# Ordering of the accumulator in the vector engine's final expert-combine loop

A Trainium2 kernel in raw Bass, reviewed for correctness before it was run.

## The reference

~~~python
import numpy as np
import jax
import jax.numpy as jnp
def _softmax(x, axis=-1):
    return jax.nn.softmax(x, axis=axis)
def _gelu(x):
    return jax.nn.gelu(x, approximate=True)
def _silu(x):
    return jax.nn.silu(x)
def _sigmoid(x):
    return jax.nn.sigmoid(x)
def _layernorm(x, axis=-1, eps=1e-05):
    m = jnp.mean(x, axis=axis, keepdims=True)
    v = jnp.var(x, axis=axis, keepdims=True)
    return (x - m) / jnp.sqrt(v + eps)
def _scatter_add(tgt, idx, src, axis=0):
    return tgt.at[idx].add(src)
def _segment_sum(src, seg, n):
    return jax.ops.segment_sum(src, seg, n)
kernel_name = 'mk_early_fusion_d1_tok_img512_r4_22b54b'
def setup_inputs(seed: int=0):
    np.random.seed(seed)
    _w = jnp.asarray
    def _rec_inputs():
        import jax
        import jax.numpy as jnp
        _rk = jax.random.key(seed)
        x = -0.000356955 + 1 * jax.random.normal(jax.random.fold_in(_rk, 1), (8, 3, 112, 112), jnp.float32)
        txt = -0.000284838 + 0.576988 * jax.random.normal(jax.random.fold_in(_rk, 2), (8, 128, 128), jnp.float32)
        return (x, txt)
    x, txt = _rec_inputs()
    def _L0_tok_setup():
        import jax, jax.numpy as jnp
        import numpy as np
        IMG = 112
        P = 16
        C = 3
        D = 128
        DC = 8
        DS = 4
        NH = IMG // P
        NPATCH = NH * NH
        PDIM = C * P * P
        BATCH = 32
        EPS = 1e-05
        key = jax.random.key(seed)
        ks = jax.random.split(key, 10)
        def lin(k, fan_in, shape):
            bound = 1.0 / np.sqrt(fan_in)
            return jax.random.uniform(k, shape, jnp.float32, -bound, bound)
        return {'images': jax.random.normal(ks[0], (BATCH, C, IMG, IMG), jnp.float32), 'W_patch': lin(ks[1], PDIM, (PDIM, D)), 'b_patch': jnp.zeros((D,), jnp.float32), 'pos_embed': jax.random.normal(ks[2], (1, NPATCH, D), jnp.float32) * 0.02, 'W_coord': lin(ks[3], D, (D, DC)), 'b_coord': jnp.zeros((DC,), jnp.float32), 'W_spinor': lin(ks[4], D, (D, DS)), 'b_spinor': jnp.zeros((DS,), jnp.float32), 'W_embed': lin(ks[5], DC, (DC, D)), 'b_embed': jnp.zeros((D,), jnp.float32), 'ln_gamma': jnp.ones((D,), jnp.float32), 'ln_beta': jnp.zeros((D,), jnp.float32), 'W_out': lin(ks[6], D, (D, D)), 'b_out': jnp.zeros((D,), jnp.float32)}
    _L0_tok_all = _L0_tok_setup()
    _L0_tok_in = {k: v for k, v in _L0_tok_all.items() if k in ('W_patch', 'b_patch', 'pos_embed', 'W_coord', 'b_coord', 'W_spinor', 'b_spinor', 'W_embed', 'b_embed', 'ln_gamma', 'ln_beta', 'W_out', 'b_out')}
    del _L0_tok_all
    def _L0_attn_setup():
        import jax, jax.numpy as jnp
        import numpy as np
        import math
        D_MODEL = 128
        NUM_HEADS = 8
        LN_EPS = 1e-05
        key = jax.random.key(seed)
        ks = jax.random.split(key, 8)
        B, L, D = (2, 512, D_MODEL)
        x = jax.random.normal(ks[0], (B, L, D), dtype=jnp.float32)
        s = 0.02
        return {'x': x, 'W_qkv': jax.random.normal(ks[1], (D, 3 * D), dtype=jnp.float32) * s, 'b_qkv': jnp.zeros((3 * D,), dtype=jnp.float32), 'W_out': jax.random.normal(ks[2], (D, D), dtype=jnp.float32) * s, 'b_out': jnp.zeros((D,), dtype=jnp.float32), 'decay_logits': jnp.zeros((NUM_HEADS,), dtype=jnp.float32), 'ln_g': jnp.ones((D,), dtype=jnp.float32), 'ln_b': jnp.zeros((D,), dtype=jnp.float32)}
    _L0_attn_all = _L0_attn_setup()
    _L0_attn_in = {k: v for k, v in _L0_attn_all.items() if k in ('W_qkv', 'b_qkv', 'W_out', 'b_out', 'decay_logits', 'ln_g', 'ln_b')}
    del _L0_attn_all
    def _L0_ffn_setup():
        import jax, jax.numpy as jnp
        import numpy as np
        B, S, D = (32, 128, 128)
        E, H, O, K = (8, 512, 128, 2)
        key = jax.random.key(seed)
        ks = jax.random.split(key, 5)
        sc = lambda k, shape, scale: jax.random.normal(k, shape, jnp.float32) * scale
        return {'x': sc(ks[0], (B, S, D), 1.0), 'attn_w': sc(ks[1], (D, 1), 0.05), 'attn_b': jnp.zeros((1,), jnp.float32), 'gate_w': sc(ks[2], (D, E), 0.05), 'gate_b': jnp.zeros((E,), jnp.float32), 'w1': sc(ks[3], (E, D, H), 0.02), 'b1': jnp.zeros((E, H), jnp.float32), 'w2': sc(ks[4], (E, H, O), 0.02), 'b2': jnp.zeros((E, O), jnp.float32)}
    _L0_ffn_all = _L0_ffn_setup()
    _L0_ffn_in = {k: v for k, v in _L0_ffn_all.items() if k in ('attn_w', 'attn_b', 'gate_w', 'gate_b', 'w1', 'b1', 'w2', 'b2')}
    del _L0_ffn_all
    return {'x': x, 'txt': txt, 'L0_tok_W_patch': _L0_tok_in['W_patch'], 'L0_tok_b_patch': _L0_tok_in['b_patch'], 'L0_tok_pos_embed': _L0_tok_in['pos_embed'], 'L0_tok_W_coord': _L0_tok_in['W_coord'], 'L0_tok_b_coord': _L0_tok_in['b_coord'], 'L0_tok_W_spinor': _L0_tok_in['W_spinor'], 'L0_tok_b_spinor': _L0_tok_in['b_spinor'], 'L0_tok_W_embed': _L0_tok_in['W_embed'], 'L0_tok_b_embed': _L0_tok_in['b_embed'], 'L0_tok_ln_gamma': _L0_tok_in['ln_gamma'], 'L0_tok_ln_beta': _L0_tok_in['ln_beta'], 'L0_tok_W_out': _L0_tok_in['W_out'], 'L0_tok_b_out': _L0_tok_in['b_out'], 'L0_attn_W_qkv': _L0_attn_in['W_qkv'], 'L0_attn_b_qkv': _L0_attn_in['b_qkv'], 'L0_attn_W_out': _L0_attn_in['W_out'], 'L0_attn_b_out': _L0_attn_in['b_out'], 'L0_attn_decay_logits': _L0_attn_in['decay_logits'], 'L0_attn_ln_g': _L0_attn_in['ln_g'], 'L0_attn_ln_b': _L0_attn_in['ln_b'], 'L0_ffn_attn_w': _L0_ffn_in['attn_w'], 'L0_ffn_attn_b': _L0_ffn_in['attn_b'], 'L0_ffn_gate_w': _L0_ffn_in['gate_w'], 'L0_ffn_gate_b': _L0_ffn_in['gate_b'], 'L0_ffn_w1': _L0_ffn_in['w1'], 'L0_ffn_b1': _L0_ffn_in['b1'], 'L0_ffn_w2': _L0_ffn_in['w2'], 'L0_ffn_b2': _L0_ffn_in['b2']}
def reference(x, txt, L0_tok_W_patch, L0_tok_b_patch, L0_tok_pos_embed, L0_tok_W_coord, L0_tok_b_coord, L0_tok_W_spinor, L0_tok_b_spinor, L0_tok_W_embed, L0_tok_b_embed, L0_tok_ln_gamma, L0_tok_ln_beta, L0_tok_W_out, L0_tok_b_out, L0_attn_W_qkv, L0_attn_b_qkv, L0_attn_W_out, L0_attn_b_out, L0_attn_decay_logits, L0_attn_ln_g, L0_attn_ln_b, L0_ffn_attn_w, L0_ffn_attn_b, L0_ffn_gate_w, L0_ffn_gate_b, L0_ffn_w1, L0_ffn_b1, L0_ffn_w2, L0_ffn_b2):
    import jax
    import jax.numpy as jnp
    def _L0_tok_ref(images, W_patch, b_patch, pos_embed, W_coord, b_coord, W_spinor, b_spinor, W_embed, b_embed, ln_gamma, ln_beta, W_out, b_out):
        import jax, jax.numpy as jnp
        import numpy as np
        IMG = 112
        P = 16
        C = 3
        D = 128
        DC = 8
        DS = 4
        NH = IMG // P
        NPATCH = NH * NH
        PDIM = C * P * P
        BATCH = 32
        EPS = 1e-05
        B = images.shape[0]
        patches = images.reshape(B, C, NH, P, NH, P)
        patches = patches.transpose(0, 2, 4, 1, 3, 5).reshape(B, NPATCH, PDIM)
        x = patches @ W_patch + b_patch + pos_embed
        coords = x @ W_coord + b_coord
        spinor = x @ W_spinor + b_spinor
        K0 = jnp.sum(spinor * spinor, axis=-1)
        x_manifold = coords @ W_embed + b_embed
        x_enh = x_manifold * K0[..., None] + x
        mu = jnp.mean(x_enh, axis=-1, keepdims=True)
        var = jnp.mean(jnp.square(x_enh - mu), axis=-1, keepdims=True)
        x_norm = (x_enh - mu) * jax.lax.rsqrt(var + EPS) * ln_gamma + ln_beta
        return x_norm @ W_out + b_out
    def _L0_attn_ref(x, W_qkv, b_qkv, W_out, b_out, decay_logits, ln_g, ln_b):
        import jax, jax.numpy as jnp
        import numpy as np
        import math
        D_MODEL = 128
        NUM_HEADS = 8
        LN_EPS = 1e-05
        B, L, D = x.shape
        H = NUM_HEADS
        E = D // H
        qkv = x @ W_qkv + b_qkv
        q, k, v = jnp.split(qkv, 3, axis=-1)
        q = q.reshape(B, L, H, E)
        k = k.reshape(B, L, H, E)
        v = v.reshape(B, L, H, E)
        q = (jax.nn.elu(q) + 1.0) / math.sqrt(E)
        k = jax.nn.elu(k) + 1.0
        lam = 0.99 + 0.01 * jax.nn.sigmoid(decay_logits)
        lam = lam.reshape(1, 1, H, 1)
        idx = jnp.arange(L, dtype=jnp.float32).reshape(1, L, 1, 1)
        decay_k = lam ** (-idx)
        decay_q = lam ** idx
        k_d = k * decay_k
        kv = jnp.einsum('blhe,blhf->blhef', k_d, v)
        mem = jnp.cumsum(kv, axis=1)
        k_sum = jnp.cumsum(k_d, axis=1)
        q_d = q * decay_q
        num = jnp.einsum('blhe,blhef->blhf', q_d, mem)
        den = jnp.einsum('blhe,blhe->blh', q_d, k_sum)[..., None] + 1e-06
        out = (num / den).reshape(B, L, D)
        out = out @ W_out + b_out
        mu = jnp.mean(out, axis=-1, keepdims=True)
        var = jnp.var(out, axis=-1, keepdims=True)
        return (out - mu) / jnp.sqrt(var + LN_EPS) * ln_g + ln_b
    def _L0_ffn_ref(x, attn_w, attn_b, gate_w, gate_b, w1, b1, w2, b2):
        import jax, jax.numpy as jnp
        import numpy as np
        B, S, D = (32, 128, 128)
        E, H, O, K = (8, 512, 128, 2)
        scores = x @ attn_w + attn_b
        aw = jax.nn.softmax(scores, axis=1)
        pooled = jnp.sum(x * aw, axis=1)
        gates = jax.nn.softmax(pooled @ gate_w + gate_b, axis=-1)
        _, idx = jax.lax.top_k(gates, K)
        mask = jnp.sum(jax.nn.one_hot(idx, E, dtype=gates.dtype), axis=-2)
        g = gates * mask
        g = g / (jnp.sum(g, axis=-1, keepdims=True) + 1e-09)
        h = jax.nn.gelu(jnp.einsum('bsd,edh->ebsh', x, w1) + b1[:, None, None, :], approximate=False)
        eo = jax.nn.gelu(jnp.einsum('ebsh,eho->ebso', h, w2) + b2[:, None, None, :], approximate=False)
        return jnp.einsum('ebso,be->bso', eo, g)
    h = _L0_tok_ref(x, L0_tok_W_patch, L0_tok_b_patch, L0_tok_pos_embed, L0_tok_W_coord, L0_tok_b_coord, L0_tok_W_spinor, L0_tok_b_spinor, L0_tok_W_embed, L0_tok_b_embed, L0_tok_ln_gamma, L0_tok_ln_beta, L0_tok_W_out, L0_tok_b_out)
    h = jnp.concatenate([h, txt], axis=1)
    h = h + _L0_attn_ref(_layernorm(h, axis=-1), L0_attn_W_qkv, L0_attn_b_qkv, L0_attn_W_out, L0_attn_b_out, L0_attn_decay_logits, L0_attn_ln_g, L0_attn_ln_b)
    h = h + _L0_ffn_ref(_layernorm(h, axis=-1), L0_ffn_attn_w, L0_ffn_attn_b, L0_ffn_gate_w, L0_ffn_gate_b, L0_ffn_w1, L0_ffn_b1, L0_ffn_w2, L0_ffn_b2)
    return h
_drawn_inputs = setup_inputs
def setup_inputs(seed=0):
    import zlib
    import numpy as np
    out = dict(_drawn_inputs(seed))
    spreads = {'L0_tok_b_patch': (0.0, 0.1),
     'L0_tok_b_coord': (0.0, 0.281),
     'L0_tok_b_spinor': (0.0, 0.347),
     'L0_tok_b_embed': (0.0, 0.1),
     'L0_tok_ln_gamma': (1.0, 0.2),
     'L0_tok_ln_beta': (0.0, 0.1),
     'L0_tok_b_out': (0.0, 0.1),
     'L0_attn_b_qkv': (0.0, 0.1),
     'L0_attn_b_out': (0.0, 0.1),
     'L0_attn_decay_logits': (0.0, 0.8),
     'L0_attn_ln_g': (1.0, 0.2),
     'L0_attn_ln_b': (0.0, 0.1),
     'L0_ffn_gate_b': (0.0, 0.8),
     'L0_ffn_b1': (0.0, 0.8),
     'L0_ffn_b2': (0.0, 0.1)}
    factors = {'L0_tok_pos_embed': 5.663, 'L0_ffn_attn_w': 6.902, 'L0_ffn_w1': 3.426, 'L0_ffn_w2': 3.215}
    for name, (base, spread) in spreads.items():
        noise = np.random.default_rng([zlib.crc32(name.encode()), seed]).standard_normal(out[name].shape)
        drawn = base * np.exp(spread * noise) if base else spread * noise
        out[name] = jnp.asarray(drawn.astype(out[name].dtype))
    for name, factor in factors.items():
        out[name] = (out[name] * factor).astype(out[name].dtype)
    return out
~~~

## The kernel before

This version failed with a data race:

~~~text
RaceCondition: Single-core race (core 0)
WRITE(acc) without proper synchronization with prior op READ(acc) which is DVE instruction #185, but this WRITE is only synchronized with DVE instructions through #184.
Prior Instruction I-1384 : DVE TensorScalarPtr out=[dt.float32@k_elu_set:R[DVE_tmp_1382][[1416, 128], [1, 177]]] in=[dt.float32@eo1_set:[[177, 128], [1, 177]], dt.float32@gate_all_set:R[DVE_tmp_1387][[16, 128], [1, 1]], dt.float32@acc_set:[[177, 128], [1, 177]]] op0=AluOpType.mult reverse0=False op1=AluOpType.add reverse1=False apply_transpose=False is_tensor_scalar_addr=False is_scalar_tensor_tensor=True is_tensor_tensor_scan=False negate_second_output=False  update:S[acc_ready]++1
Current Instruction I-1367 : DVE TensorScalarPtr out=[dt.float32@acc_set:[[177, 128], [1, 177]]] in=[dt.float32@eo0_set:[[177, 128], [1, 177]], dt.float32@gate_all_set:R[DVE_tmp_1370][[16, 128], [1, 1]], dt.float32@q_dec_set:R[DVE_tmp_1376][[1416, 128], [1, 177]]] op0=AluOpType.mult reverse0=False op1=AluOpType.add reverse1=False apply_transpose=False is_tensor_scalar_addr=False is_scalar_tensor_tensor=True is_tensor_tensor_scan=False negate_second_output=False  update:S[acc_ready]++1
~~~

~~~python
from contextlib import ExitStack
import numpy as np
import concourse.bass as bass
from concourse import mybir
F32 = mybir.dt.float32
I32 = mybir.dt.int32
U32 = mybir.dt.uint32
ALU = mybir.AluOpType
ACT = mybir.ActivationFunctionType
AX_X = mybir.AxisListType.X
BATCH, CHANNELS, IMAGE, PATCH = 8, 3, 112, 16
GRID = IMAGE // PATCH
PATCHES = GRID * GRID
PATCH_DIM = CHANNELS * PATCH * PATCH
PATCH_CHUNKS = PATCH_DIM // 128
TEXT = 128
D = 128
COORDS, SPINOR = 8, 4
SPINOR_AT = 32
SEQ = PATCHES + TEXT
COLS = BATCH * SEQ
TOK_COLS = BATCH * PATCHES
HEADS = 8
HEAD = D // HEADS
EXPERTS, HIDDEN, TOP = 8, 512, 2
HID_CHUNKS = HIDDEN // 128
EPS = 1e-5
PER = 2
GROUPS = BATCH // PER
GC = PER * SEQ
BANK = 512
LO = 128
HI = SEQ - LO
UNITS = BATCH * TOP
MATS = [("coord_spinor", D), ("embed", D), ("tok_out", D), ("qkv", 3 * D), ("attn_out", D), ("gate", EXPERTS),
        ("bias_v", D), ("bias_gate", EXPERTS), ("pos", PATCHES),
        ("ones_mean", D), ("spinor_sum", D), ("block_ones", D), ("causal", LO), ("position", SEQ),
        ("diag", BATCH * TOP)]
VECS = ["b_patch", "b_coord_spinor", "b_embed", "tok_gamma", "tok_beta", "b_tok_out", "b_q", "b_k", "b_attn_out",
        "decay", "attn_gamma", "attn_beta", "pool_w", "pool_b"]
AT = {}
for _name, _n in MATS + [(_v, 1) for _v in VECS]:
    AT[_name] = (sum(n for _, n in AT.values()), _n)
PARAM_COLS = sum(n for _, n in AT.values())
W1_AT, W2_AT, B1_AT, B2_AT = 0, HIDDEN, 2 * HIDDEN, 2 * HIDDEN + HID_CHUNKS
EXPERT_COLS = B2_AT + 1
def build(nc, patches, text, w_patch, params, experts, out):
    ctx = ExitStack()
    with ctx:
        def sb(name, shape, dt=F32):
            return ctx.enter_context(nc.sbuf_tensor(name, shape, dt))
        def sem(name):
            return ctx.enter_context(nc.semaphore(name))
        prm = sb("prm", [128, PARAM_COLS])
        patch_in = sb("patch_in", [128, PATCH_CHUNKS, TOK_COLS])
        patch_w = sb("patch_w", [128, PATCH_CHUNKS, D])
        expert_w = sb("expert_w", [128, EXPERTS, EXPERT_COLS])
        x_tok = sb("x_tok", [128, TOK_COLS])
        coord_spin = sb("coord_spin", [128, TOK_COLS])
        manifold = patch_in[:, 0, :]
        x_enh = patch_in[:, 1, :]
        tok_c = patch_in[:, 2, :]
        tok_sq = patch_in[:, 3, :]
        tok_rstd = patch_in[:, 4, :]
        tok_n = patch_in[:, 5, :]
        h = sb("h", [128, COLS])
        h_beta = sb("h_beta", [128, COLS])
        centered = sb("centered", [128, COLS])
        squares = sb("squares", [128, COLS])
        rstd = sb("rstd", [128, COLS])
        xn = sb("xn", [128, COLS])
        q_exp = sb("q_exp", [128, COLS])
        q_pos = sb("q_pos", [128, COLS])
        q_elu = sb("q_elu", [128, COLS])
        k_exp = sb("k_exp", [128, COLS])
        k_pos = sb("k_pos", [128, COLS])
        k_elu = sb("k_elu", [128, COLS])
        q_dec = sb("q_dec", [128, COLS])
        k_dec = sb("k_dec", [128, COLS])
        k_sum = k_exp
        h1 = q_dec
        logvar = k_pos
        qk_sum = k_pos
        den = q_exp
        rden = q_pos
        att = q_elu
        q_heads = sb("q_heads", [128, HEADS, COLS])
        decay_q = sb("decay_q", [128, SEQ])
        decay_k = sb("decay_k", [128, SEQ])
        ones = sb("ones", [128, SEQ])
        lam = sb("lam", [128, 8])
        w_out_c = sb("w_out_c", [128, D])
        out_stat = sb("out_stat", [128, 4])
        pool_w128 = sb("pool_w128", [128, 128])
        eps_col = sb("eps_col", [128, 2])
        x_fix = [sb(f"x_fix{p}", [128, SEQ]) for p in range(2)]
        k_fix = [sb(f"k_fix{p}", [128, SEQ]) for p in range(2)]
        v_lo = [sb(f"v_lo{p}", [128, HEADS, 2 * HEAD]) for p in range(2)]
        v_hi = [sb(f"v_hi{p}", [128, HEADS, 2 * HEAD]) for p in range(2)]
        s_lo = [sb(f"s_lo{p}", [128, HEADS, SEQ]) for p in range(2)]
        s_hi = [sb(f"s_hi{p}", [HI, HEADS, HI]) for p in range(2)]
        attn_x = k_exp
        pool_exp = squares
        score_max = sb("score_max", [128, BATCH])
        score_shift = sb("score_shift", [128, BATCH])
        score_bias = sb("score_bias", [128, BATCH])
        exp_sum = sb("exp_sum", [128, BATCH])
        exp_rsum = sb("exp_rsum", [128, BATCH])
        pooled_raw = sb("pooled_raw", [128, BATCH])
        pooled = sb("pooled", [128, BATCH])
        scratch = sb("scratch", [128, SEQ])
        gl = sb("gl", [BATCH, 8, EXPERTS])
        gate_idx = sb("gate_idx", [BATCH, EXPERTS], U32)
        gate_cat = sb("gate_cat", [BATCH, 2, TOP])
        gate_rows = sb("gate_rows", [BATCH, 2, UNITS])
        gate_all = sb("gate_all", [128, UNITS])
        expert_of = sb("expert_of", [1, UNITS], I32)
        w_fix = [q_heads[:, k, 0:EXPERT_COLS] for k in range(4)]
        hid = [q_heads[:, 4 + k, 0:HID_CHUNKS * SEQ].rearrange("p (c l) -> p c l", c=HID_CHUNKS) for k in range(2)]
        eo = [sb(f"eo{k}", [128, SEQ]) for k in range(2)]
        acc = sb("acc", [128, SEQ])
        out_sb = k_elu
        ps = ctx.enter_context(nc.psum_tensor("ps", [128, 8 * BANK], F32))
        def P(name):
            at, n = AT[name]
            return prm[:, at:at + n]
        def bank(k, n=GC, rows=slice(0, 128), at=0):
            return ps[rows, k * BANK + at:k * BANK + at + n]
        def gbank(g, k=0):
            return ps[:, bass.ds(g * BANK + k * BANK, GC)]
        def gcols(t, g):
            return t[:, bass.ds(g * GC, GC)]
        def bcols(t, b):
            return t[:, bass.ds(b * SEQ, SEQ)]
        names = """patches_loaded params_loaded text_loaded experts_loaded
            embed_done x_ready coords_done coord_spin_ready manifold_done manifold_ready enh_mul enh_ready
            tok_mean_done tok_centered tok_squared tok_var_done tok_log tok_rstd_ready tok_mul tok_normed tok_out_done
            tok_in_h h_beta_ready
            ln1_mean_done ln1_centered ln1_squared ln1_var_done ln1_log ln1_rstd_ready ln1_normed
            ln3_mean_done ln3_centered ln3_squared ln3_var_done ln3_log ln3_rstd_ready ln3_normed
            out_done out_centered out_var_done out_log out_rstd_ready out_mul h1_ready
            setup_vec setup_act setup_pool w_out_c_ready bias_mean_done decay_ready
            q_done k_done q_exp_ready k_exp_ready k_pos_ready q_elu_ready k_elu_ready q_dec_ready k_dec_ready
            q_heads_loaded k_sum_ready qk_sum_ready den_done den_ready rden_ready
            fix_ready v_done v_ready lo_done lo_masked lo_copied hi_done hi_masked av_done att_ready
            score_done score_max_ready score_shift_ready score_bias_ready pool_exp_ready pooled_step pooled_ready
            gate_done gate_step gate_exp_ready gate_rows_ready gate_bcast_done gates_ready
            w_fixed up_done hid_ready down_done eo_ready acc_ready out_stored""".split()
        S = {n: sem(n) for n in names}
        def w(eng, name, value):
            eng.wait_ge(S[name], value)
        block = ctx.enter_context(nc.Block())
        @block.sync
        def _(sp):
            sp.dma_start(patch_w[:], w_patch).then_inc(S["patches_loaded"], 16)
            sp.dma_start(patch_in[:], patches).then_inc(S["patches_loaded"], 16)
            h_text = h[:, :].rearrange("p (b l) -> p b l", b=BATCH)[:, :, PATCHES:SEQ]
            sp.dma_start(h_text, text).then_inc(S["text_loaded"], 16)
            sp.dma_start(expert_w[:], experts).then_inc(S["experts_loaded"], 16)
            w(sp, "setup_pool", 1)
            with sp.Fori(0, GROUPS) as g:
                at = sp.snap(g * GC)
                w(sp, "q_dec_ready", g + 1)
                for hd in range(HEADS):
                    rows = slice(HEAD * hd, HEAD * hd + HEAD)
                    sp.dma_start(q_heads[rows, hd, bass.ds(at, GC)],
                                 q_dec[rows, bass.ds(at, GC)]).then_inc(S["q_heads_loaded"], 16)
            with sp.Fori(0, BATCH) as b:
                at = sp.snap(b * SEQ)
                added = sp.snap(b * TOP + TOP)
                w(sp, "acc_ready", added)
                sp.dma_start(out[:, bass.ds(at, SEQ)], out_sb[:, bass.ds(at, SEQ)]).then_inc(S["out_stored"], 16)
            w(sp, "out_stored", 16 * BATCH)
        @block.gpsimd
        def _(pool):
            nc.gpsimd.memset(q_heads[:], 0.0).then_inc(S["setup_pool"], 1)
            w(pool, "text_loaded", 16)
            w(pool, "tok_in_h", 1)
            w(pool, "params_loaded", 16)
            nc.gpsimd.tensor_scalar(h_beta[:], h[:], P("attn_beta"), None, ALU.add).then_inc(S["h_beta_ready"], 1)
            w(pool, "decay_ready", 3)
            with pool.Fori(0, GROUPS) as g:
                for src, dec, dst, got, made in ((q_elu, decay_q, q_dec, "q_elu_ready", "q_dec_ready"),
                                                 (k_elu, decay_k, k_dec, "k_elu_ready", "k_dec_ready")):
                    w(pool, got, g + 1)
                    nc.gpsimd.tensor_tensor(gcols(dst, g).rearrange("p (b l) -> p b l", b=PER),
                                            gcols(src, g).rearrange("p (b l) -> p b l", b=PER),
                                            dec[:, :].unsqueeze(1).to_broadcast([128, PER, SEQ]),
                                            ALU.mult).then_inc(S[made], 1)
            with pool.Fori(0, GROUPS) as g:
                w(pool, "k_sum_ready", (g + 1) * PER)
                nc.gpsimd.tensor_tensor(gcols(qk_sum, g), gcols(q_dec, g), gcols(k_sum, g),
                                        ALU.mult).then_inc(S["qk_sum_ready"], 1)
            def fix(b, p):
                nc.gpsimd.tensor_copy(x_fix[p][:], bcols(xn, b)).then_inc(S["fix_ready"], 1)
                nc.gpsimd.tensor_copy(k_fix[p][:], bcols(k_dec, b)).then_inc(S["fix_ready"], 1)
            w(pool, "ln1_normed", GROUPS)
            w(pool, "k_dec_ready", GROUPS)
            fix(0, 0)
            fix(1, 1)
            with pool.Fori(1, GROUPS) as i:
                for p in range(2):
                    w(pool, "hi_done", i * 2 + (p - 1))
                    fix(i * 2 + p, p)
            def fetch(u, k):
                e = pool.value_load(expert_of[0:1, bass.ds(u, 1)], min_val=0, max_val=EXPERTS - 1)
                nc.gpsimd.tensor_copy(
                    w_fix[k], expert_w[:, bass.ds(e, 1), :].rearrange("p a n -> p (a n)")
                ).then_inc(S["w_fixed"], 1)
            w(pool, "experts_loaded", 16)
            w(pool, "gates_ready", 2)
            for k in range(4):
                fetch(k, k)
            with pool.Fori(1, UNITS // 4) as i:
                for k in range(4):
                    w(pool, "eo_ready", i * 4 + (k - 3))
                    fetch(i * 4 + k, k)
        @block.scalar
        def _(act):
            nc.scalar.dma_start(prm[:], params).then_inc(S["params_loaded"], 16)
            nc.scalar.preload_act_table_set("natural_log_exp_and_others")
            w(act, "params_loaded", 16)
            nc.scalar.activation(lam[:, 0:1], P("decay"), ACT.Exp, scale=-1.0).then_inc(S["setup_act"], 1)
            w(act, "setup_vec", 7)
            nc.scalar.activation(lam[:, 4:5], lam[:, 3:4], ACT.Ln).then_inc(S["setup_act"], 1)
            w(act, "setup_act", 2)
            nc.scalar.mul(lam[:, 5:6], lam[:, 4:5], -1.0).then_inc(S["setup_act"], 1)
            w(act, "setup_act", 3)
            nc.scalar.activation(decay_q[:], P("position"), ACT.Exp, scale=lam[:, 4:5]).then_inc(S["decay_ready"], 1)
            nc.scalar.activation(decay_k[:], P("position"), ACT.Exp, scale=lam[:, 5:6]).then_inc(S["decay_ready"], 1)
            w(act, "coords_done", 1)
            nc.scalar.activation(coord_spin[0:COORDS, :], bank(1, TOK_COLS, slice(0, COORDS)), ACT.Identity,
                                 bias=P("b_coord_spinor")[0:COORDS, :]).then_inc(S["coord_spin_ready"], 1)
            sp_rows = slice(SPINOR_AT, SPINOR_AT + SPINOR)
            nc.scalar.activation(coord_spin[sp_rows, :], bank(1, TOK_COLS, sp_rows), ACT.Square,
                                 bias=P("b_coord_spinor")[sp_rows, :]).then_inc(S["coord_spin_ready"], 1)
            w(act, "manifold_done", 1)
            nc.scalar.activation(manifold, bank(2, TOK_COLS), ACT.Identity,
                                 bias=P("b_embed")).then_inc(S["manifold_ready"], 1)
            w(act, "tok_centered", 1)
            nc.scalar.activation(tok_sq, tok_c, ACT.Square).then_inc(S["tok_squared"], 1)
            w(act, "tok_var_done", 1)
            nc.scalar.activation(tok_sq, bank(5, TOK_COLS), ACT.Ln, bias=eps_col[:, 0:1]).then_inc(S["tok_log"], 1)
            w(act, "tok_log", 1)
            nc.scalar.activation(tok_rstd, tok_sq, ACT.Exp, scale=-0.5).then_inc(S["tok_rstd_ready"], 1)
            def squares_of(ln):
                with act.Fori(0, GROUPS) as g:
                    w(act, ln + "_centered", g + 1)
                    nc.scalar.activation(gcols(squares, g), gcols(centered, g),
                                         ACT.Square).then_inc(S[ln + "_squared"], 1)
            def rstd_of(ln):
                with act.Fori(0, GROUPS) as g:
                    w(act, ln + "_var_done", g + 1)
                    nc.scalar.activation(gcols(logvar, g), gbank(g, 4), ACT.Ln,
                                         bias=eps_col[:, 0:1]).then_inc(S[ln + "_log"], 1)
                    w(act, ln + "_log", g + 1)
                    nc.scalar.activation(gcols(rstd, g), gcols(logvar, g), ACT.Exp,
                                         scale=-0.5).then_inc(S[ln + "_rstd_ready"], 1)
            squares_of("ln1")
            rstd_of("ln1")
            with act.Fori(0, GROUPS) as g:
                w(act, "q_done", g + 1)
                nc.scalar.activation(gcols(q_exp, g), gbank(g), ACT.Exp, bias=P("b_q")).then_inc(S["q_exp_ready"], 1)
                nc.scalar.activation(gcols(q_pos, g), gbank(g), ACT.Relu, bias=P("b_q")).then_inc(S["q_exp_ready"], 1)
                w(act, "k_done", g + 1)
                nc.scalar.activation(gcols(k_exp, g), gbank(g, 4), ACT.Exp,
                                     bias=P("b_k")).then_inc(S["k_exp_ready"], 1)
            with act.Fori(0, GROUPS) as g:
                w(act, "den_done", g + 1)
                nc.scalar.activation(gcols(den, g), gbank(g), ACT.Identity,
                                     bias=eps_col[:, 1:2]).then_inc(S["den_ready"], 1)
            def copy_lo(b, p):
                for pair in range(HEADS // 2):
                    w(act, "lo_masked", b * 4 + (pair + 1))
                    nc.scalar.activation(
                        s_lo[p][:, 2 * pair:2 * pair + 2, LO:SEQ],
                        bank(pair).rearrange("p (a l) -> p a l", a=2)[:, :, LO:SEQ],
                        ACT.Copy).then_inc(S["lo_copied"], 1)
            copy_lo(0, 0)
            copy_lo(1, 1)
            with act.Fori(1, GROUPS) as i:
                for p in range(2):
                    w(act, "av_done", i * 2 + (p - 1))
                    copy_lo(i * 2 + p, p)
            with act.Fori(0, GROUPS) as g:
                w(act, "out_done", g + 1)
                nc.scalar.activation(gcols(squares, g), gbank(g), ACT.Square,
                                     bias=out_stat[:, 3:4]).then_inc(S["out_centered"], 1)
                nc.scalar.activation(gcols(centered, g), gbank(g), ACT.Identity,
                                     bias=out_stat[:, 3:4]).then_inc(S["out_centered"], 1)
            rstd_of("out")
            squares_of("ln3")
            rstd_of("ln3")
            w(act, "score_bias_ready", 1)
            with act.Fori(0, BATCH) as b:
                nc.scalar.activation(
                    bcols(pool_exp, b),
                    ps[:, bass.ds((b // PER) * BANK + (b % PER) * SEQ, SEQ)],
                    ACT.Exp, bias=score_bias[:, bass.ds(b, 1)],
                    accum_out=exp_sum[:, bass.ds(b, 1)]).then_inc(S["pool_exp_ready"], 1)
            w(act, "gate_step", 2)
            nc.scalar.activation(gl[:, 2, :], gl[:, 0, :], ACT.Exp, bias=gl[:, 1, 0:1],
                                 accum_out=gl[:, 1, 1:2]).then_inc(S["gate_exp_ready"], 1)
            nc.scalar.preload_act_table(ACT.Gelu)
            def gelu_hidden(u, k):
                if not isinstance(u, int) or u >= 2:
                    w(act, "down_done", u - 1)
                for c in range(HID_CHUNKS):
                    if c % 2 == 0:
                        w(act, "up_done", u * 2 + (c // 2 + 1))
                    ins = nc.scalar.activation(hid[k % 2][:, c, :], bank(2 * (k % 2) + c // 2, SEQ, at=(c % 2) * SEQ),
                                               ACT.Gelu, bias=w_fix[k][:, B1_AT + c:B1_AT + c + 1])
                    ins.then_inc(S["hid_ready"], 1)
            def gelu_out(u, k):
                w(act, "down_done", u + 1)
                if not isinstance(u, int) or u >= 2:
                    w(act, "acc_ready", u - 1)
                nc.scalar.activation(eo[k % 2][:], bank(4 + k % 2, SEQ), ACT.Gelu,
                                     bias=w_fix[k][:, B2_AT:B2_AT + 1]).then_inc(S["eo_ready"], 1)
            gelu_hidden(0, 0)
            for k in range(3):
                gelu_hidden(k + 1, k + 1)
                gelu_out(k, k)
            with act.Fori(1, UNITS // 4) as i:
                for k in range(4):
                    gelu_hidden(i * 4 + k, k)
                    gelu_out(i * 4 + (k - 1), (k + 3) % 4)
            gelu_out(UNITS - 1, 3)
        @block.vector
        def _(dve):
            dve.memset(eps_col[:, 0:1], EPS).then_inc(S["setup_vec"], 1)
            dve.memset(eps_col[:, 1:2], 1e-6).then_inc(S["setup_vec"], 1)
            dve.memset(ones[:], 1.0).then_inc(S["setup_vec"], 1)
            dve.memset(coord_spin[:], 0.0).then_inc(S["setup_vec"], 1)
            w(dve, "setup_act", 1)
            dve.tensor_scalar(lam[:, 1:2], lam[:, 0:1], 1.0, None, ALU.add).then_inc(S["setup_vec"], 1)
            w(dve, "setup_vec", 5)
            dve.reciprocal(lam[:, 2:3], lam[:, 1:2]).then_inc(S["setup_vec"], 1)
            w(dve, "setup_vec", 6)
            dve.tensor_scalar(lam[:, 3:4], lam[:, 2:3], 0.01, 0.99, ALU.mult, ALU.add).then_inc(S["setup_vec"], 1)
            w(dve, "embed_done", 1)
            dve.scalar_tensor_tensor(
                out=x_tok[:, :].rearrange("p (b n) -> p b n", b=BATCH),
                in0=bank(0, TOK_COLS).rearrange("p (b n) -> p b n", b=BATCH), scalar=P("b_patch"),
                in1=P("pos").unsqueeze(1).to_broadcast([128, BATCH, PATCHES]),
                op0=ALU.add, op1=ALU.add).then_inc(S["x_ready"], 1)
            for p in range(2):
                dve.memset(v_lo[p][:], 0.0).then_inc(S["setup_vec"], 1)
                dve.memset(v_hi[p][:], 0.0).then_inc(S["setup_vec"], 1)
            w(dve, "manifold_ready", 1)
            dve.tensor_tensor(manifold, manifold, bank(3, TOK_COLS), ALU.mult).then_inc(S["enh_mul"], 1)
            w(dve, "enh_mul", 1)
            dve.tensor_tensor(x_enh, manifold, x_tok[:], ALU.add).then_inc(S["enh_ready"], 1)
            dve.reduce_sum(out_stat[:, 0:1], P("attn_out"), axis=AX_X).then_inc(S["w_out_c_ready"], 1)
            w(dve, "w_out_c_ready", 1)
            dve.tensor_scalar(out_stat[:, 1:2], out_stat[:, 0:1], 1.0 / D, None, ALU.mult).then_inc(S["w_out_c_ready"], 1)
            w(dve, "w_out_c_ready", 2)
            dve.tensor_scalar(w_out_c[:], P("attn_out"), out_stat[:, 1:2], None,
                              ALU.subtract).then_inc(S["w_out_c_ready"], 1)
            w(dve, "tok_mean_done", 1)
            dve.tensor_tensor(tok_c, x_enh, bank(4, TOK_COLS), ALU.subtract).then_inc(S["tok_centered"], 1)
            w(dve, "decay_ready", 2)
            dve.tensor_scalar(decay_q[:], decay_q[:], float(HEAD) ** -0.5, None, ALU.mult).then_inc(S["decay_ready"], 1)
            dve.tensor_scalar(pool_w128[:], ones[:, 0:128], P("pool_w"), None, ALU.mult).then_inc(S["w_out_c_ready"], 1)
            w(dve, "bias_mean_done", 1)
            dve.tensor_tensor(out_stat[:, 3:4], P("b_attn_out"), bank(6, 1), ALU.subtract)\
               .then_inc(S["w_out_c_ready"], 1)
            w(dve, "tok_rstd_ready", 1)
            dve.tensor_tensor(tok_n, tok_c, tok_rstd, ALU.mult).then_inc(S["tok_mul"], 1)
            w(dve, "tok_mul", 1)
            dve.tensor_scalar(tok_n, tok_n, P("tok_gamma"), P("tok_beta"), ALU.mult, ALU.add)\
               .then_inc(S["tok_normed"], 1)
            w(dve, "tok_out_done", 1)
            h_tok = h[:, :].rearrange("p (b l) -> p b l", b=BATCH)[:, :, 0:PATCHES]
            dve.tensor_scalar(h_tok, bank(7, TOK_COLS).rearrange("p (b n) -> p b n", b=BATCH),
                              P("b_tok_out"), None, ALU.add).then_inc(S["tok_in_h"], 1)
            def center(ln, src):
                with dve.Fori(0, GROUPS) as g:
                    w(dve, ln + "_mean_done", g + 1)
                    dve.tensor_tensor(gcols(centered, g), gcols(src, g), gbank(g),
                                      ALU.subtract).then_inc(S[ln + "_centered"], 1)
            def normalize(ln, dst):
                with dve.Fori(0, GROUPS) as g:
                    w(dve, ln + "_rstd_ready", g + 1)
                    dve.tensor_tensor(gcols(dst, g), gcols(centered, g), gcols(rstd, g),
                                      ALU.mult).then_inc(S[ln + "_normed"], 1)
            w(dve, "text_loaded", 16)
            center("ln1", h)
            normalize("ln1", xn)
            with dve.Fori(0, GROUPS) as g:
                w(dve, "q_exp_ready", g * 2 + 2)
                dve.scalar_tensor_tensor(out=gcols(q_elu, g), in0=gcols(q_exp, g), scalar=1.0, in1=gcols(q_pos, g),
                                         op0=ALU.min, op1=ALU.add).then_inc(S["q_elu_ready"], 1)
                w(dve, "k_exp_ready", g + 1)
                dve.tensor_scalar(gcols(k_pos, g), gbank(g, 4), P("b_k"), 0.0, ALU.add, ALU.max)\
                   .then_inc(S["k_pos_ready"], 1)
                w(dve, "k_pos_ready", g + 1)
                dve.scalar_tensor_tensor(out=gcols(k_elu, g), in0=gcols(k_exp, g), scalar=1.0, in1=gcols(k_pos, g),
                                         op0=ALU.min, op1=ALU.add).then_inc(S["k_elu_ready"], 1)
            w(dve, "q_dec_ready", GROUPS)
            w(dve, "k_dec_ready", GROUPS)
            with dve.Fori(0, BATCH) as b:
                dve.tensor_tensor_scan(bcols(k_sum, b), ones[:], bcols(k_dec, b), 0.0,
                                       ALU.mult, ALU.add).then_inc(S["k_sum_ready"], 1)
            with dve.Fori(0, GROUPS) as g:
                w(dve, "den_ready", g + 1)
                dve.reciprocal(gcols(rden, g), gcols(den, g)).then_inc(S["rden_ready"], 1)
            w(dve, "rden_ready", GROUPS)
            def masks(b, p):
                w(dve, "v_done", b + 1)
                for rows, at, dst in ((128, 0, v_lo[p]), (HI, D, v_hi[p])):
                    heads = dst[0:rows, :, :].rearrange("p (j r) c -> p j (r c)", r=2)
                    for r in range(2):
                        src = bank(5, D, slice(0, rows), at).rearrange("p (j r c) -> p j r c", r=2, c=HEAD)[:, :, r, :]
                        bias = P("bias_v")[0:rows, :].rearrange("p (j r c) -> p j r c", r=2, c=HEAD)[:, :, r, :]
                        dve.tensor_tensor(heads[:, :, 3 * HEAD * r:3 * HEAD * r + HEAD], src, bias,
                                          ALU.add).then_inc(S["v_ready"], 1)
                for pair in range(HEADS // 2):
                    w(dve, "lo_done", b * 4 + (pair + 1))
                    dve.tensor_tensor(s_lo[p][:, 2 * pair:2 * pair + 2, 0:LO],
                                      bank(pair).rearrange("p (a l) -> p a l", a=2)[:, :, 0:LO],
                                      P("causal").unsqueeze(1).to_broadcast([128, 2, LO]),
                                      ALU.mult).then_inc(S["lo_masked"], 1)
                w(dve, "hi_done", b + 1)
                dve.tensor_tensor(s_hi[p][:], bank(4, HEADS * HI, slice(0, HI)).rearrange("p (a l) -> p a l", a=HEADS),
                                  P("causal")[0:HI, 0:HI].unsqueeze(1).to_broadcast([HI, HEADS, HI]),
                                  ALU.mult).then_inc(S["hi_masked"], 1)
            def divide(b, p):
                w(dve, "av_done", b + 1)
                dve.tensor_tensor(bcols(att, b), bank(6 + p, SEQ), bcols(rden, b), ALU.mult)\
                   .then_inc(S["att_ready"], 1)
            masks(0, 0)
            masks(1, 1)
            divide(0, 0)
            with dve.Fori(1, GROUPS) as i:
                for p in range(2):
                    masks(i * 2 + p, p)
                    divide(i * 2 + (p - 1), 1 - p)
            divide(BATCH - 1, 1)
            w(dve, "h_beta_ready", 1)
            with dve.Fori(0, GROUPS) as g:
                w(dve, "out_rstd_ready", g + 1)
                dve.tensor_tensor(gcols(attn_x, g), gcols(centered, g), gcols(rstd, g),
                                  ALU.mult).then_inc(S["out_mul"], 1)
                w(dve, "out_mul", g + 1)
                dve.scalar_tensor_tensor(out=gcols(h1, g), in0=gcols(attn_x, g), scalar=P("attn_gamma"),
                                         in1=gcols(h_beta, g), op0=ALU.mult, op1=ALU.add).then_inc(S["h1_ready"], 1)
            center("ln3", h1)
            normalize("ln3", xn)
            with dve.Fori(0, GROUPS) as g:
                w(dve, "score_done", g + 1)
                dve.reduce_max(score_max[:, bass.ds(g * PER, PER)], gbank(g).rearrange("p (b l) -> p b l", b=PER),
                               axis=AX_X).then_inc(S["score_max_ready"], 1)
            w(dve, "score_max_ready", GROUPS)
            dve.tensor_scalar(score_shift[:], score_max[:], P("pool_b"), None, ALU.add)\
               .then_inc(S["score_shift_ready"], 1)
            w(dve, "score_shift_ready", 1)
            dve.tensor_scalar(score_bias[:], score_shift[:], -1.0, P("pool_b"), ALU.mult, ALU.add)\
               .then_inc(S["score_bias_ready"], 1)
            w(dve, "ln3_normed", GROUPS)
            with dve.Fori(0, BATCH) as b:
                w(dve, "pool_exp_ready", b + 1)
                dve.scalar_tensor_tensor(out=bcols(attn_x, b), in0=bcols(xn, b), scalar=1.0, in1=bcols(pool_exp, b),
                                         op0=ALU.mult, op1=ALU.mult,
                                         accum_out=pooled_raw[:, bass.ds(b, 1)]).then_inc(S["pooled_step"], 1)
            dve.reciprocal(exp_rsum[:], exp_sum[:]).then_inc(S["pooled_step"], 1)
            w(dve, "pooled_step", BATCH + 1)
            dve.tensor_tensor(pooled[:], pooled_raw[:], exp_rsum[:], ALU.mult).then_inc(S["pooled_ready"], 1)
            w(dve, "gate_done", 1)
            dve.tensor_tensor(gl[:, 0, :], bank(4, EXPERTS, slice(0, BATCH)), P("bias_gate")[0:BATCH, :], ALU.add)\
               .then_inc(S["gate_step"], 1)
            w(dve, "gate_step", 1)
            dve.tensor_reduce(gl[:, 1, 0:1], gl[:, 0, :], axis=AX_X, op=ALU.max, negate=True)\
               .then_inc(S["gate_step"], 1)
            w(dve, "gate_exp_ready", 1)
            dve.reciprocal(gl[:, 1, 2:3], gl[:, 1, 1:2]).then_inc(S["gate_step"], 1)
            w(dve, "gate_step", 3)
            dve.tensor_scalar(gl[:, 3, :], gl[:, 2, :], gl[:, 1, 2:3], None, ALU.mult).then_inc(S["gate_step"], 1)
            w(dve, "gate_step", 4)
            dve.max(gl[:, 4, :], gl[:, 3, :]).then_inc(S["gate_step"], 1)
            w(dve, "gate_step", 5)
            dve.max_index(gate_idx[:], gl[:, 4, :], gl[:, 3, :]).then_inc(S["gate_step"], 1)
            dve.tensor_tensor(gl[:, 1, 3:4], gl[:, 4, 0:1], gl[:, 4, 1:2], ALU.add).then_inc(S["gate_step"], 1)
            w(dve, "gate_step", 7)
            dve.tensor_scalar(gl[:, 1, 4:5], gl[:, 1, 3:4], 1e-9, None, ALU.add).then_inc(S["gate_step"], 1)
            dve.tensor_copy(gate_cat[:, 1, :], gate_idx[:, 0:TOP]).then_inc(S["gate_step"], 1)
            w(dve, "gate_step", 9)
            dve.reciprocal(gl[:, 1, 5:6], gl[:, 1, 4:5]).then_inc(S["gate_step"], 1)
            w(dve, "gate_step", 10)
            dve.tensor_scalar(gate_cat[:, 0, :], gl[:, 4, 0:TOP], gl[:, 1, 5:6], None, ALU.mult)\
               .then_inc(S["gate_step"], 1)
            w(dve, "gate_step", 11)
            for kind in range(2):
                dve.tensor_tensor(gate_rows[:, kind, :].rearrange("p (b s) -> p b s", s=TOP),
                                  P("diag")[0:BATCH, :].rearrange("p (b s) -> p b s", s=TOP),
                                  gate_cat[:, kind, :].unsqueeze(1).to_broadcast([BATCH, BATCH, TOP]),
                                  ALU.mult).then_inc(S["gate_rows_ready"], 1)
            w(dve, "gate_bcast_done", 1)
            dve.tensor_copy(gate_all[:], bank(5, UNITS)).then_inc(S["gates_ready"], 1)
            dve.tensor_copy(expert_of[:], bank(5, UNITS, slice(0, 1), at=UNITS)).then_inc(S["gates_ready"], 1)
            w(dve, "gates_ready", 2)
            with dve.Fori(0, BATCH) as b:
                w(dve, "eo_ready", b * 2 + 1)
                dve.scalar_tensor_tensor(out=acc[:], in0=eo[0][:], scalar=gate_all[:, bass.ds(b * 2, 1)],
                                         in1=bcols(h1, b), op0=ALU.mult, op1=ALU.add).then_inc(S["acc_ready"], 1)
                w(dve, "acc_ready", b * 2 + 1)
                w(dve, "eo_ready", b * 2 + 2)
                dve.scalar_tensor_tensor(out=bcols(out_sb, b), in0=eo[1][:], scalar=gate_all[:, bass.ds(b * 2 + 1, 1)],
                                         in1=acc[:], op0=ALU.mult, op1=ALU.add).then_inc(S["acc_ready"], 1)
        @block.tensor
        def _(pe):
            def mm(*args, **kw):
                return nc.tensor.matmul(*args, **kw)
            w(pe, "patches_loaded", 32)
            for c in range(PATCH_CHUNKS):
                last = mm(bank(0, TOK_COLS), patch_w[:, c, :], patch_in[:, c, :], start=(c == 0),
                          stop=(c == PATCH_CHUNKS - 1))
            last.then_inc(S["embed_done"], 1)
            w(pe, "params_loaded", 16)
            w(pe, "x_ready", 1)
            mm(bank(1, TOK_COLS), P("coord_spinor"), x_tok[:], start=True, stop=True).then_inc(S["coords_done"], 1)
            w(pe, "setup_vec", 4)
            w(pe, "coord_spin_ready", 2)
            mm(bank(2, TOK_COLS), P("embed"), coord_spin[:], start=True, stop=True)
            mm(bank(3, TOK_COLS), P("spinor_sum"), coord_spin[:], start=True, stop=True)\
                .then_inc(S["manifold_done"], 1)
            mm(bank(6, 1), P("ones_mean"), P("b_attn_out"), start=True, stop=True).then_inc(S["bias_mean_done"], 1)
            w(pe, "enh_ready", 1)
            mm(bank(4, TOK_COLS), P("ones_mean"), x_enh, start=True, stop=True).then_inc(S["tok_mean_done"], 1)
            w(pe, "tok_squared", 1)
            mm(bank(5, TOK_COLS), P("ones_mean"), tok_sq, start=True, stop=True).then_inc(S["tok_var_done"], 1)
            w(pe, "tok_normed", 1)
            mm(bank(7, TOK_COLS), P("tok_out"), tok_n, start=True, stop=True).then_inc(S["tok_out_done"], 1)
            def stat(src, ready, k, done, per=1):
                with pe.Fori(0, GROUPS) as g:
                    if ready:
                        w(pe, ready, g * per + per)
                    mm(gbank(g, k), P("ones_mean"), gcols(src, g), start=True, stop=True).then_inc(S[done], 1)
            w(pe, "text_loaded", 16)
            w(pe, "tok_in_h", 1)
            stat(h, None, 0, "ln1_mean_done")
            stat(squares, "ln1_squared", 4, "ln1_var_done")
            qkv = P("qkv")
            with pe.Fori(0, GROUPS) as g:
                w(pe, "ln1_normed", g + 1)
                mm(gbank(g), qkv[:, 0:D], gcols(xn, g), start=True, stop=True).then_inc(S["q_done"], 1)
                mm(gbank(g, 4), qkv[:, D:2 * D], gcols(xn, g), start=True, stop=True).then_inc(S["k_done"], 1)
            with pe.Fori(0, GROUPS) as g:
                w(pe, "qk_sum_ready", g + 1)
                mm(gbank(g), P("block_ones"), gcols(qk_sum, g), start=True, stop=True).then_inc(S["den_done"], 1)
            def scores(b, p, first=False):
                w(pe, "fix_ready", b * 2 + 2)
                if not first:
                    w(pe, "v_ready", b * 4)
                mm(bank(5, D), x_fix[p][:, 0:LO], qkv[:, 2 * D:3 * D], start=True, stop=True)
                mm(bank(5, D, slice(0, HI), at=D), x_fix[p][:, LO:SEQ], qkv[:, 2 * D:3 * D], start=True,
                   stop=True).then_inc(S["v_done"], 1)
                for pair in range(HEADS // 2):
                    if not first:
                        w(pe, "lo_masked", b * 4 + (pair - 3))
                        w(pe, "lo_copied", b * 4 + (pair - 3))
                    mm(bank(pair), k_fix[p][:, 0:LO], q_heads[:, 2 * pair:2 * pair + 2, bass.ds(b * SEQ, SEQ)],
                       start=True, stop=True).then_inc(S["lo_done"], 1)
                if not first:
                    w(pe, "hi_masked", b)
                mm(bank(4, HEADS * HI, slice(0, HI)), k_fix[p][:, LO:SEQ],
                   q_heads[:, :, bass.ds(b * SEQ + LO, HI)], start=True, stop=True).then_inc(S["hi_done"], 1)
            def values(b, p):
                w(pe, "v_ready", b * 4 + 4)
                w(pe, "lo_masked", b * 4 + 4)
                w(pe, "lo_copied", b * 4 + 4)
                w(pe, "hi_masked", b + 1)
                if not isinstance(b, int) or b >= 2:
                    w(pe, "att_ready", b - 1)
                for r in range(2):
                    for vals, scs, rows, at in ((v_lo[p], s_lo[p], 128, 0), (v_hi[p], s_hi[p], HI, LO)):
                        for j in range(HEADS // 2):
                            hd = 2 * j + r
                            last = mm(bank(6 + p, SEQ - at, slice(32 * j, 32 * j + 32), at=at),
                                      vals[0:rows, hd, :], scs[0:rows, hd, :],
                                      start=(r == 0 and at == 0), stop=(r == 1 and at > 0))
                last.then_inc(S["av_done"], 1)
            w(pe, "setup_vec", 11)
            w(pe, "q_heads_loaded", 16 * HEADS * GROUPS)
            w(pe, "den_ready", GROUPS)
            scores(0, 0, first=True)
            scores(1, 1)
            values(0, 0)
            with pe.Fori(1, GROUPS) as i:
                for p in range(2):
                    scores(i * 2 + p, p)
                    values(i * 2 + (p - 1), 1 - p)
            values(BATCH - 1, 1)
            w(pe, "w_out_c_ready", 5)
            with pe.Fori(0, GROUPS) as g:
                w(pe, "att_ready", g * 2 + 2)
                mm(gbank(g), w_out_c[:], gcols(att, g), start=True, stop=True).then_inc(S["out_done"], 1)
            stat(squares, "out_centered", 4, "out_var_done", per=2)
            stat(h1, "h1_ready", 0, "ln3_mean_done")
            stat(squares, "ln3_squared", 4, "ln3_var_done")
            with pe.Fori(0, GROUPS) as g:
                w(pe, "ln3_normed", g + 1)
                mm(gbank(g), pool_w128[:], gcols(xn, g), start=True, stop=True).then_inc(S["score_done"], 1)
            w(pe, "pooled_ready", 1)
            mm(bank(4, EXPERTS, slice(0, BATCH)), pooled[:], P("gate"), start=True, stop=True)\
                .then_inc(S["gate_done"], 1)
            w(pe, "gate_rows_ready", 2)
            mm(bank(5, 2 * UNITS), ones[0:BATCH, 0:128], gate_rows[:, :, :].rearrange("p k n -> p (k n)"),
               start=True, stop=True).then_inc(S["gate_bcast_done"], 1)
            def up(u, k):
                w(pe, "w_fixed", u + 1)
                if not isinstance(u, int) or u >= 2:
                    w(pe, "hid_ready", u * 4 - 4)
                b = u // TOP
                for c in range(HID_CHUNKS):
                    last = mm(bank(2 * (k % 2) + c // 2, SEQ, at=(c % 2) * SEQ),
                              w_fix[k][:, W1_AT + 128 * c:W1_AT + 128 * (c + 1)], bcols(xn, b), start=True, stop=True)
                    if c % 2:
                        last.then_inc(S["up_done"], 1)
            def down(u, k):
                w(pe, "hid_ready", u * 4 + 4)
                if not isinstance(u, int) or u >= 2:
                    w(pe, "eo_ready", u - 1)
                for c in range(HID_CHUNKS):
                    last = mm(bank(4 + k % 2, SEQ), w_fix[k][:, W2_AT + 128 * c:W2_AT + 128 * (c + 1)],
                              hid[k % 2][:, c, :], start=(c == 0), stop=(c == HID_CHUNKS - 1))
                last.then_inc(S["down_done"], 1)
            up(0, 0)
            for k in range(3):
                up(k + 1, k + 1)
                down(k, k)
            with pe.Fori(1, UNITS // 4) as i:
                for k in range(4):
                    up(i * 4 + k, k)
                    down(i * 4 + (k - 1), (k + 3) % 4)
            down(UNITS - 1, 3)
def _param_array(t):
    prm = np.zeros((128, PARAM_COLS), np.float32)
    def put(name, a, row=0):
        at, n = AT[name]
        a = np.asarray(a, np.float32)
        a = a[:, None] if a.ndim == 1 else a
        prm[row:row + a.shape[0], at:at + a.shape[1]] = a
    at, _ = AT["coord_spinor"]
    put("coord_spinor", t["L0_tok_W_coord"])
    prm[:, at + SPINOR_AT:at + SPINOR_AT + SPINOR] = t["L0_tok_W_spinor"]
    put("embed", t["L0_tok_W_embed"])
    put("tok_out", t["L0_tok_W_out"])
    put("qkv", t["L0_attn_W_qkv"])
    put("attn_out", t["L0_attn_W_out"])
    put("gate", t["L0_ffn_gate_w"])
    put("bias_v", np.broadcast_to(t["L0_attn_b_qkv"][2 * D:], (128, D)))
    put("bias_gate", np.broadcast_to(t["L0_ffn_gate_b"], (128, EXPERTS)))
    put("pos", t["L0_tok_pos_embed"][0].T)
    put("ones_mean", np.full((128, D), 1.0 / D))
    put("spinor_sum", np.ones((SPINOR, D)), SPINOR_AT)
    head_of = np.arange(D) // HEAD
    put("block_ones", head_of[:, None] == head_of[None, :])
    put("causal", np.arange(LO)[None, :] >= np.arange(128)[:, None])
    put("position", np.broadcast_to(np.arange(SEQ), (128, SEQ)))
    put("diag", np.repeat(np.eye(BATCH), TOP, axis=1))
    put("b_patch", t["L0_tok_b_patch"])
    put("b_coord_spinor", t["L0_tok_b_coord"])
    put("b_coord_spinor", t["L0_tok_b_spinor"], SPINOR_AT)
    put("b_embed", t["L0_tok_b_embed"])
    put("tok_gamma", t["L0_tok_ln_gamma"])
    put("tok_beta", t["L0_tok_ln_beta"])
    put("b_tok_out", t["L0_tok_b_out"])
    put("b_q", t["L0_attn_b_qkv"][:D])
    put("b_k", t["L0_attn_b_qkv"][D:2 * D])
    put("b_attn_out", t["L0_attn_b_out"])
    put("decay", np.repeat(t["L0_attn_decay_logits"], HEAD))
    put("attn_gamma", t["L0_attn_ln_g"])
    put("attn_beta", t["L0_attn_ln_b"])
    put("pool_w", t["L0_ffn_attn_w"])
    put("pool_b", np.broadcast_to(t["L0_ffn_attn_b"], (128,)))
    return prm
def kernel(**inputs):
    import concourse.bacc as _bacc
    from concourse.bass_utils import run_bass_kernel_spmd as _run
    t = {k: np.asarray(v) for k, v in inputs.items()}
    patches = t["x"].reshape(BATCH, CHANNELS, GRID, PATCH, GRID, PATCH).transpose(1, 3, 5, 0, 2, 4)
    arrays = {
        "patches": patches.reshape(PATCH_CHUNKS, 128, TOK_COLS).transpose(1, 0, 2),
        "text": t["txt"].transpose(2, 0, 1),
        "w_patch": t["L0_tok_W_patch"].reshape(PATCH_CHUNKS, 128, D).transpose(1, 0, 2),
        "params": _param_array(t),
        "experts": np.concatenate([
            t["L0_ffn_w1"].transpose(1, 0, 2),
            t["L0_ffn_w2"].reshape(EXPERTS, HID_CHUNKS, 128, D).transpose(2, 0, 1, 3).reshape(128, EXPERTS, HIDDEN),
            t["L0_ffn_b1"].reshape(EXPERTS, HID_CHUNKS, 128).transpose(2, 0, 1),
            t["L0_ffn_b2"].T[:, :, None]], axis=2),
    }
    nc = _bacc.Bacc("TRN2", target_bir_lowering=False, num_devices=1)
    arrays = {k: np.ascontiguousarray(a) for k, a in arrays.items()}
    args = [nc.dram_tensor(k, a.shape, mybir.dt.from_np(a.dtype), kind="ExternalInput").ap()
            for k, a in arrays.items()]
    out = nc.dram_tensor("out", (D, COLS), F32, kind="ExternalOutput").ap()
    build(nc, *args, out)
    r = _run(nc, [arrays], core_ids=[0])
    return np.ascontiguousarray(r.results[0]["out"].reshape(D, BATCH, SEQ).transpose(1, 2, 0))
~~~

## The change

The kernel runs the whole early-fusion block on one core: patch tokenizer, decayed linear attention, and a top-2 mixture of experts. In the last stage the vector engine combines two gated expert outputs per batch with the residual, using one `acc` buffer. The edit makes each trip of that loop wait for its second multiply-add to finish, so that the next trip may overwrite `acc`.

~~~diff
--- before.py
+++ after.py
@@ -506,8 +506,9 @@
                 w(dve, "acc_ready", b * 2 + 1)
                 w(dve, "eo_ready", b * 2 + 2)
                 dve.scalar_tensor_tensor(out=bcols(out_sb, b), in0=eo[1][:], scalar=gate_all[:, bass.ds(b * 2 + 1, 1)],
                                          in1=acc[:], op0=ALU.mult, op1=ALU.add).then_inc(S["acc_ready"], 1)
+                w(dve, "acc_ready", b * 2 + 2)
         @block.tensor
         def _(pe):
             def mm(*args, **kw):
                 return nc.tensor.matmul(*args, **kw)
~~~

## The check

The check is the build for the chip, then a run in the instruction-level simulator with its race detector on. The run must end, and the outputs must be finite and agree with the reference within bounds. The ways it can end:

A. it passes
B. a data race: two accesses to the same memory (SBUF, PSUM or DRAM) that nothing orders, a PSUM bank conflict among them
C. a semaphore race: a wait that different increments can meet, or an increment or clear that is not ordered with a wait and can change what the wait sees
D. deadlock or hang: instructions wait on each other for ever, whether the build finds the cycle, the simulator stops, or the run times out
E. NaN or inf turns up in an output or on the way
F. wrong values: finite, but they differ from the reference by more than the check allows
G. a read of memory that was never written or still holds another tile's data, or an access out of bounds
H. the build refuses the kernel: no space, an operand or instruction that the hardware rules do not allow, or a check of the builder such as low-precision accumulation
I. the chip stops the program with an error

## The review, before the run

**The reported pair.** The earlier report names a write of `acc` in trip b+1 against the read of `acc` by the second multiply-add of trip b. That read increments `acc_ready` to 2b+2. The new `w(dve, "acc_ready", b * 2 + 2)` closes each trip, so the first write of the next trip follows that read. Inside a trip, `w(dve, "acc_ready", b * 2 + 1)` still orders the write of `acc` before its read.

**Counts on `acc_ready`.** Only DVE increments it, twice per trip, 16 in all. In trip 0 the waits are 1 and 2, in trip 7 they are 15 and 16. Each is met by an instruction already issued, so the new wait cannot hang. SP waits for `b * TOP + TOP`, which is 2b+2 and covers the write of `bcols(out_sb, b)`.

**`eo[k % 2]`.** ACT rewrites it for unit u after `w(act, "acc_ready", u - 1)`, which means DVE finished unit u-2. DVE reads it after `eo_ready` reaches u+1. Unit 3 waits for `acc_ready` 2 and unit 15 for 14. Safe.

**Parts of the pipeline the earlier run may not have reached.**
- `w_fix[k]`: Pool refills it for unit u after `eo_ready` u-3, when `gelu_out(u-4)` is done. That followed `down_done`, which followed `hid_ready`, so both PE reads and both ACT bias reads are finished.
- `hid[k % 2]`: `gelu_hidden(u)` waits for `down_done` u-1, so `down(u-2)` has read it.
- Banks 0 to 3: `up(u)` waits for `hid_ready` 4u-4, so all four reads of unit u-2 are done. ACT waits for `up_done` per bank, two per unit, so PE has left a bank before ACT reads it.
- Banks 4 and 5: `down(u)` waits for `eo_ready` u-1, so `gelu_out(u-2)` has drained the bank. DVE touches no PSUM in this loop.

**Deadlock.** `up(4)` needs `w_fixed` 5, which needs `eo_ready` 1, hence `down(0)`. PE issues `down(0)` three units earlier. `gelu_out(2)` needs `acc_ready` 1, which needs only `eo_ready` 1. The same distances hold in every later trip; units 4 to 15 are covered by i = 1..3, and the tail runs `down` and `gelu_out` for unit 15.

**Output.** The eight stores read disjoint, never rewritten columns of `out_sb`, and share `out_stored`. The only wait is for the total, 16 * 8, so partial DMA completions cannot mislead it. `out_sb` aliases `k_elu`, whose last Pool readers finished before `k_dec_ready` reached `GROUPS`.

**Values.**
- Patch order is (C, P, P) by (B, Gh, Gw), as in the reference.
- `min(exp, 1) + relu` is elu+1; the 0.25 scale sits in `decay_q`.
- Keys 0 to 127 and 128 to 176 are masked separately. Queries 128 and up see all low keys, so a plain copy is right there.
- In `values`, each 32-row quadrant has its own `start`. The Trainium skill's PSUM page says that flag clears written-bits per bank and quadrant, so the four column groups do not disturb each other.
- In `up`, the second `start` in a bank clears bits only. The first half is complete and its data stays.
- Centring `w_out_c` over its columns and the bias by its mean reproduces the layernorm's mean removal.
- `score_bias` reduces to minus the raw maximum. The top-2 weights are divided by their sum plus 1e-9.
- The expert columns 512 + 512 + 4 + 1 match `W1_AT` to `B2_AT`; 1029 fits in 1416.
- Everything but `gate_idx` and `expert_of` is fp32. The largest decay factor is about 0.99^-176, near 6, so nothing overflows.

**Uninitialised reads.** `q_heads`, `v_lo`, `v_hi` and `coord_spin` are zeroed first. `s_hi` is read only in its 49 rows. Earlier stages and the first combine trip had already executed in the failing run.

**Build.** The edit adds one wait whose value is already formed in the same trip for `eo_ready`. No new buffer or operand form appears.

**Least trusted place.** The final comparison has not been reached before, so a difference in the Gelu or a near tie in the top-2 choice would show first now. The algebra gives no sign of either.

Chances: A 0.89, B 0.04, C 0.01, D 0.01, E 0.01, F 0.03, G 0.005, H 0.005, I 0.00.

Forecast: A

## The result

The version passed the check.

## Why

**The accumulator.** In each trip the first multiply-add writes `acc` and the second reads it. `w(dve, "acc_ready", b * 2 + 1)` orders that write before that read. The added `w(dve, "acc_ready", b * 2 + 2)` orders the read before the next trip's write.

The earlier run shows that this second order was missing. Without it the race detector reported `WRITE(acc)` against a `READ(acc)` "which is DVE instruction #185", with the write "only synchronized with DVE instructions through #184". The line is the only difference between the two versions, and the new one passes.

**Why the other waits did not cover it.** The next trip's first multiply-add already waits for `eo_ready` at 2b+3, which belongs to unit u = 2b+2. ACT's `gelu_out` for that unit waits for `w(act, "acc_ready", u - 1)`, which is 2b+1. That count covers trip b's first multiply-add and stops one short of the second. This fits the gap of one in the tool's numbers. The report does not name the trip.

Both accesses are on DVE, and issue order alone did not satisfy the detector. The Trainium skill's page on VectorE perf modes says the drain between ops does not make a same-engine read after a write safe. The pair here is a write after a read, which that measurement does not cover.

**The value of the wait.** `acc_ready` rises twice per trip, so it is 2b+2 once both multiply-adds of trip b are done.
- A wait for `b * 2 + 1` would already have been met and would have left the race. Not run.
- The same line placed after the loop would have ordered nothing between trips. Not run.
- In a wait for `b * 2 + 3`, the waiter stands at the end of trip b. The increment it needs stands later in DVE's code, in the first multiply-add of trip b+1. DVE would have waited on itself for ever. Not run.

**No new cycle.** The second multiply-add of trip 0 needs `eo_ready` 2, and `gelu_out` skips its `acc_ready` wait for units 0 and 1. From unit 2 on, ACT asks for u-1, which DVE can reach from earlier units alone. In trip 7 the new wait asks for 16, the total, so it is met.

**Neighbouring buffers.** `eo[k % 2]` has two copies. ACT rewrites one for unit u only after `acc_ready` reaches u-1, so unit u-2 has been consumed. Asking for u-2 there would have let ACT overwrite a buffer that DVE might still read. Not run.

The store of `out_sb` waits for `added`, which is `b * TOP + TOP`, or 2b+2. That count includes the second multiply-add, which writes those columns. The columns differ in each trip, so DVE need not wait for the stores.

**Hidden units.** `up` waits for `hid_ready` at `u * 4 - 4`, so ACT has read the banks of unit u-2. `down` waits for `eo_ready` at `u - 1`, so its output bank is drained. Pool refills `w_fix[k]` after `eo_ready` reaches u-3, four units behind.

**What the evidence does not settle.** The pass shows that the whole kernel ran without a reported race and that the outputs agreed within bounds. It does not show the margin, nor whether each of the other waits is needed. Whether the earlier version would have given wrong numbers is also open, since its report gives no output comparison.

## On a chip

The Trainium skill's page on ScalarE activation LUTs says that the chip evaluates functions from generated tables, with measured `exp` error up to 165 ULP, so the margin for `Exp`, `Ln` and `Gelu` on a chip remains open. Nothing shown tells how closely the simulator follows those tables. No run on a chip is shown, with or without the added wait.

## The review in hindsight

The forecast was right. The deciding step was to match the added wait to the reported pair: "The new `w(dve, "acc_ready", b * 2 + 2)` closes each trip, so the first write of the next trip follows that read." The review then counted two increments per trip, 16 in all, and showed that the new wait could not hang. It checked the reuse of `eo`, `hid`, `w_fix` and the banks, each at its own distance, before concluding.

One thing was left out. The review did not explain why the existing `eo_ready` and `acc_ready` waits had not already ordered the pair. Following `w(act, "acc_ready", u - 1)` for u = 2b+2 gives 2b+1, one short, which matches the tool's "#184" against "#185". That step would have confirmed from the code that 2b+2 is the lowest sufficient count. It does not change the conclusion.

## What to carry to other kernels

When one buffer is written and read again in every trip of a loop, check both edges: the write before its read, and that read before the next trip's write. Do the second check even when both instructions are on the same engine, because the race detector reported exactly such a pair here. Follow any indirect wait through the other engine with real counts, since a chain that stops one increment short orders the wrong instruction. When an engine waits on a semaphore that it increments itself, also check that no increment the wait needs stands later in that engine's own code.
